# A change to a kernel

A Trainium2 kernel in raw Bass. Each change is traced through the code before it is run; then its result is given, and at the end why.

## The inputs

From the reference program:

~~~python
kernel_name = 'mk_xattn_ffn_d1_seqx_r8_1b0d84'
~~~

The reference program's inputs, by name, type and shape:

~~~text
x: float32 [64, 64, 256]
ctx_2048: float32 [64, 64, 256]
mask_BxSx4224_bf0: bool [64, 64, 528]
L0_xattn_wq: float32 [256, 256]
L0_xattn_wk: float32 [256, 256]
L0_xattn_wv: float32 [256, 256]
L0_xattn_wo: float32 [256, 256]
L0_ffn_router_weight: float32 [32, 256]
L0_ffn_w_gate: float32 [32, 256, 96]
L0_ffn_w_up: float32 [32, 256, 96]
L0_ffn_w_down: float32 [32, 96, 256]
L0_ffn_sw_gate: float32 [256, 512]
L0_ffn_sw_up: float32 [256, 512]
L0_ffn_sw_down: float32 [512, 256]
L0_ffn_sgate_w: float32 [256, 1]
~~~

## The kernel

This version passes the check below. Parts that the changes do not touch are left out, as marked.

~~~python
from contextlib import ExitStack
import numpy as np
import concourse.bass as bass
from concourse import mybir
ALU = mybir.AluOpType
ACT = mybir.ActivationFunctionType
AXIS = mybir.AxisListType
F32 = mybir.dt.float32
F32R = mybir.dt.float32r
BF16 = mybir.dt.bfloat16
F16 = mybir.dt.float16
I32 = mybir.dt.int32
U32 = mybir.dt.uint32
P = 128
D = 256
DC = D // P
SEQ = 64
EXPERTS = 32
# ... lines 19 to 24 stand in the diff
RING = 6
BLOCK_SCATTERS = 2 * TOP
def build_xattn_moe(nc, x, ctx, ctx_t, wq_t, wk_t, wv_t, wo_t, router_t, w_gate_up, w_down,
                    sw_gate_up, sw_down, sent, returned, out):
# ... lines 29 to 35 stand in the diff
    FB = FS // P
    EARLY = 3
# ... lines 38 to 49 stand in the diff
            return stack.enter_context(nc.sbuf_tensor(name, shape, dt))
        def sem(name):
# ... lines 52 to 61 left out
        hnt = sb("hnt", [P, DC, tokens])
        w_gu = sb("w_gu", [P, DC, EXPERTS, 2 * F])
# ... lines 64 to 68 left out
        arena = sb("arena", [P, 8192])
        w_dn = arena[0:F, 0:EXPERTS * D].rearrange("f (e d) -> f e d", e=EXPERTS)
# ... lines 71 to 86 left out
        arena2 = sb("arena2", [P, 4096])
        w_hi = [by_chunk(w_hi_all, n) for n in range(4)]
# ... lines 89 to 104 stand in the diff
        moments = sb("moments", [P, 2, 2])
        rstd = sb("rstd", [P, 2])
# ... lines 107 to 118 left out
        gate_den = sb("gate_den", [P, tiles])
# ... lines 120 to 127 left out
        before = sb("before", [P, P], F16)
        ones_h = sb("ones_h", [P, P], F16)
        onehot = sb("onehot", [P, 2, TOP, EXPERTS], F16)
        chosen = [sb(f"chosen{n}", [P, 2, EXPERTS], F16) for n in range(2)]
# ... lines 132 to 154 stand in the diff
        back = sb("back", [P, slot_tiles], I32)
        psum = [stack.enter_context(nc.psum_tensor(f"bank{i}", [P, 512], F32)) for i in range(8)]
        b_t, b_q, b_k, b_v, b_s, b_p, b_o, b_y = psum
# ... lines 158 to 165 stand in the diff
        gate_banks, up_banks, sum_banks = (b_q, b_s), (b_v, b_k), (b_y, b_o)
        S = {n: sem(n) for n in (
            "consts", "dve_consts", "no_rows", "shared_w", "expert_w", "down_w",
# ... lines 169 to 175 left out
            "onehot_ready", "chosen_ready", "taken_ready", "pos_psum", "pos_read", "slot_ready",
# ... lines 177 to 182 stand in the diff
        w_in = [sem(f"{w}_in") for w in ("wq", "wk", "wv", "wo", "router")]
# ... lines 184 to 186 left out
        rows_sent = [sem(f"rows_sent{u}") for u in range(RING)]
        tile_in = [sem(f"tile_in{u}") for u in range(RING)]
        down_sent = [sem(f"down_sent{u}") for u in range(DOWNS)]
        picked_in = [sem(f"picked_in{u}") for u in range(YR)]
        AMID, BEHIND = EARLY, EARLY + 1
        POOL_CONSTS = 17
        IDENT_MADE = 5
# ... lines 194 to 200 stand in the diff
        def there(b):
            return 0 <= b < blocks
# ... lines 203 to 210 stand in the diff
        assert len(TURNS) == groups - BEHIND and sum(map(sum, TURNS)) == tiles // 2
        def weighed_by(g, f):
            done = sum(map(sum, TURNS[:max(g - BEHIND, 0)]))
            return done + (sum(TURNS[g - BEHIND][:f + 1]) if g >= BEHIND else 0)
        block = stack.enter_context(nc.Block())
        @block.sync
        def _(sp):
            def load_x(b):
                u, n = b % 2, b // 2
                if n > 0:
                    sp.wait_ge(x_in[u], 16 * n)
                sp.dma_start(resid[:, 2 * b:2 * b + 2, :], x_v[:, 2 * b:2 * b + 2, :]) \
                    .then_inc(x_in[u], 16)
            def load_ctx_t(b):
                wait(sp, "scores_psum", b - 1)
                sp.dma_start(ctxt_sb[b % 2], ctx_t_v[:, :, 256 * b:256 * b + 256]) \
                    .then_inc(ctxt_in[b % 2], 16)
            def load_ctx(b):
                wait(sp, "o_psum", b - 1)
                sp.dma_start(ctx_sb[b % 2], ctx_v[:, 2 * b:2 * b + 2, :]).then_inc(ctx_in[b % 2], 16)
            load_x(0)
            for n in range(-2, blocks):
# ... lines 233 to 238 left out
                if n == 0:
                    sp.wait_ge(S["consts"], POOL_CONSTS)
                    sp.dma_start(sent_head, no_row.unsqueeze(1).broadcast_to([P, EXPERTS, ROW])) \
                        .then_inc(S["no_rows"], 16)
                if n in (3, 4):
                    c = n - 3
                    sp.dma_start(ws_gu[:, c, :], sw_gate_up[:, c, :]).then_inc(S["shared_w"], 16)
                if n == 5:
                    sp.dma_start(ws_d[:, :, :], sw_down).then_inc(S["shared_w"], 16)
                if n >= 0:
                    e = EXPERTS // blocks
                    sp.dma_start(w_gu[:, :, e * n:e * n + e, :], w_gate_up[:, :, e * n:e * n + e, :]) \
# ... lines 251 to 271 stand in the diff
            for i in range(tiles // 2):
                wait(sp, "pick_step", 2 * TOP * (i - YR + 1))
                sp.dma_start(picked[i % YR], returned_v[:, 2 * i:2 * i + 2, :, :]) \
                    .then_inc(picked_in[i % YR], 16)
            sp.wait_ge(S["pick_step"], TOP * tiles)
            for t in range(tiles - GT, tiles):
                sp.wait_ge(S["shared_added"], t + 1)
                sp.dma_start(out_v[:, t, :], tile_of(t)).then_inc(S["out_done"], 16)
            sp.wait_ge(S["out_done"], 16 * (groups - 1 + GT))
        @block.gpsimd
        def _(pool):
# ... lines 283 to 285 left out
            pool.memset(upto[:, :], 1.0).then_inc(c, 1)
# ... lines 287 to 309 left out
            pool.memset(ones_e[:, :], 1.0).then_inc(c, 1)
# ... lines 311 to 323 left out
            def number(b):
# ... lines 325 to 380 left out
        def _(act):
# ... lines 382 to 395 left out
            for n in range(-1, blocks + 2):
# ... lines 397 to 424 left out
                if there(n - 1):
                    wait(act, "y_psum", n - 1)
                    wait(act, "o_psum", n)
                    act.copy(ot_hi.rearrange("p c t -> p (c t)"), b_o[:, :]).then_inc(S["ot_ready"], 1)
                if there(n + 1):
                    wait(act, "k_psum", n + 2)
                    act.copy(kt.rearrange("p c t -> p (c t)"), b_k[:, :]).then_inc(S["kt_ready"], 1)
                if there(n - 2):
                    b = n - 2
                    wait(act, "hnt_psum", b + 1)
                    act.copy(hnt[:, :, 256 * b:256 * b + 256],
                             b_t[:, :].rearrange("p (c t) -> p c t", c=DC)).then_inc(S["hnt_ready"], 1)
# ... lines 437 to 442 left out
                if there(n - 2):
                    b = n - 2
                    wait(act, "logits_psum", b + 1)
                    act.copy(logits[:, 2 * b:2 * b + 2, :], logit_view).then_inc(S["logits_ready"], 1)
            shared_silu(0, 3)
            act.wait_ge(S["route_dve"], MARK["diffs"])
# ... lines 449 to 454 left out
            def expert_gt(pair):
                wait(act, "gu_psum", pair - 1)
                wait(act, "gt_psum", pair + 1)
                act.copy(gt[pair % 2].rearrange("p s c q -> p (s c q)"), gt_banks[pair % 2][:, :]) \
                    .then_inc(S["gt_ready"], 1)
            def expert_silu(pair):
                wait(act, "act_et_psum", pair - 1)
# ... lines 462 to 473 stand in the diff
                    act.activation(act_t[:, k // 2, :], b_s[:, :], ACT.Silu).then_inc(S["silu_ready"], 1)
            def store(g):
                act.wait_ge(S["pick_step"], TOP * GT * (g + 1))
                act.wait_ge(S["shared_added"], GT * (g + 1))
# ... lines 478 to 491 left out
        def _(pe):
# ... lines 493 to 499 left out
            def three_products(out_view, column, stationary, moving, late_sem=None, count=0):
                terms = [(0, 0), (0, 1), (1, 0)] if column else [(0, 0), (1, 0), (0, 1)]
                for n, (s_part, m_part) in enumerate(terms):
                    if n == 2 and late_sem is not None:
# ... lines 504 to 508 left out
            def shared_products(g, f, bank, first_column, done):
                at = first_column + P * f
# ... lines 511 to 545 left out
            for n in range(-1, blocks + 3):
# ... lines 547 to 557 left out
                if there(n):
# ... lines 559 to 564 left out
                    for j in range(2):
                        for c in range(DC):
                            for h in range(2):
                                at = P * j + SEQ * h
                                last = pe.matmul(scores[SEQ * h:SEQ * h + SEQ, j, :, SEQ * h:SEQ * h + SEQ],
                                                 qt[:, c, at:at + SEQ], keys_of[u][:, :, c, at:at + SEQ],
                                                 start=(c == 0), stop=(c == DC - 1),
                                                 tile_position=(0, SEQ * h))
                    last.then_inc(S["scores_psum"], 1)
                if there(n - 1):
# ... lines 575 to 577 left out
                    for j in range(2):
                        for s in range(2):
                            at = 256 * j + P * s
# ... lines 581 to 590 left out
                if there(n - 1):
# ... lines 592 to 596 left out
                    for c in range(DC):
                        for j in range(2):
                            at = 256 * c + P * j
# ... lines 600 to 637 left out
                if there(n - 2):
# ... lines 639 to 642 left out
                    for j in range(2):
                        at = 256 * b + P * j
# ... lines 645 to 648 left out
                if there(n - 3):
# ... lines 650 to 653 left out
                    wait(pe, "qt_ready", min(n + 2, blocks))
                    wait(pe, "silu_ready", n - blocks + 2 if (n - blocks) % 2 else n - blocks + 1)
# ... lines 656 to 660 left out
            wait(pe, "taken_ready", 2 * blocks)
# ... lines 662 to 664 left out
            for g in range(1, EARLY):
                for f in range(FB):
# ... lines 667 to 686 stand in the diff
                        at = 256 * s + P * c
                        last = pe.transpose(gt_banks[pair % 2][:, at:at + P],
                                            rows[:, u, s, P * c:P * c + P], ident[:, :])
# ... lines 690 to 697 stand in the diff
                return values
# ... lines 699 to 709 stand in the diff
                wait(pe, "act_et_ready", pair)
                for s in range(2):
                    last = pe.transpose(b_v[0:F, P * s:P * s + P],
                                        act_e[pair % 2][:, s, :], ident[:, :])
                last.then_inc(S["act_et_psum"], 1)
# ... lines 715 to 724 stand in the diff
                if t >= 0:
                    wait(pe, "shared_act", FB * g + FB)
                    wait(pe, "shared_added", GT * g + t)
                    for f in range(FB):
# ... lines 729 to 731 left out
                elif k % 2 == 0:
                    wait(pe, "shared_psum", g)
                    wait(pe, "silu_ready", FB * g + f)
                    wait(pe, "shared_act", FB * g + f)
                    shared_products(g, f, b_s, 0, "sg_psum")
                else:
                    wait(pe, "silu_ready", FB * g + f + 1)
# ... lines 739 to 743 left out
            pe.wait_ge(S["shared_added"], GT * EARLY)
            for pair in range(pairs):
# ... lines 746 to 751 left out
                if ahead:
# ... lines 753 to 763 stand in the diff
            shared_gate(BEHIND, 1)
            expert_down(pairs - 1, e[pairs - 1])
            shared_up(BEHIND, 0)
            pe.wait_ge(S["down_ready"], pairs - 1)
            shared_up(BEHIND, 1)
            pe.wait_ge(S["down_ready"], pairs)
# ... lines 770 to 774 left out
        def _(dve):
# ... lines 776 to 795 left out
            def shared_mul(g, f):
                wait(dve, "silu_ready", FB * g + f + 1)
                wait(dve, "su_psum", FB * g + f + 1)
# ... lines 799 to 808 left out
            for n in range(-2, blocks + 3):
# ... lines 810 to 910 left out
                if there(n - 3):
                    b = n - 3
                    wait(dve, "pos_read", b + 1)
                    with nc.allow_low_precision(reason="one whole number and zeros"):
                        dve.tensor_reduce(slot[:, 2 * b:2 * b + 2, :], slot_prod[:, :, :, :], AXIS.X,
                                          ALU.add).then_inc(S["slot_ready"], 1)
# ... lines 917 to 926 left out
            made = [0]
            def made_by(ins, mark=None):
                ins.then_inc(S["route_dve"], 1)
                made[0] += 1
                if mark is not None:
                    assert MARK[mark] == made[0], (mark, made[0])
                return made[0]
            def after(count):
                dve.wait_ge(S["route_dve"], count)
            made_by(dve.tensor_tensor(top_diff[:, :, :], top_val[:, :, 0:TOP],
                                      top_val[:, :, 0:1].broadcast_to([P, tiles, TOP]), ALU.subtract),
# ... lines 938 to 985 stand in the diff
            after(n)
            n = made_by(dve.reciprocal(shared_gate[:, :], gate_den[:, :]))
            made_by(dve.reciprocal(top_sum[:, :], top_sum[:, :]), "gate_den")
            after(made[0])
            made_by(dve.tensor_tensor(combine[:, :, :], combine[:, :, :],
                                      top_sum[:, :].unsqueeze(2).broadcast_to([P, tiles, TOP]),
                                      ALU.mult))
            shared_add(0)
            for g in range(1, EARLY):
                for f in range(2 if g == 1 else 0, FB):
# ... lines 996 to 1011 stand in the diff
                u = pair % DOWNS
                if pair >= DOWNS:
                    dve.wait_ge(down_sent[u], 32 * (pair // DOWNS))
                wait(dve, "down_psum", pair + 1)
                dve.tensor_copy(down_e[u].rearrange("p s d -> p (s d)"), down_banks[pair % 2][:, :]) \
                    .then_inc(S["down_ready"], 1)
            def back_of(half, step):
                u = 2 * half % RING
                first = 4 * half
# ... lines 1021 to 1027 stand in the diff
                                      .broadcast_to([P, 4, TOP]), ALU.is_equal) \
                        .then_inc(S["meant_ready"], 1)
                if step == 1:
                    wait(dve, "meant_ready", half + 1)
                    wait(dve, "back_ready", half)
                    dve.tensor_tensor(meant_no[:, :, :], meant[:, :, :], meta[:, :, TOP:2 * TOP],
                                      ALU.mult).then_inc(S["meant_no_ready"], 1)
                if step == 2:
                    wait(dve, "meant_no_ready", half + 1)
                    dve.tensor_reduce(back_to[:, :], meant_no[:, :, :], AXIS.X, ALU.add) \
                        .then_inc(S["back_to_ready"], 1)
                if step == 3:
                    wait(dve, "back_to_ready", half + 1)
                    dve.tensor_tensor(back[:, first:first + 4], back_to[:, :],
                                      slot_no[:, first:first + 4], ALU.max) \
                        .then_inc(S["back_ready"], 1)
            def unit_add(t):
                wait(dve, "unit_psum", t + 1)
# ... lines 1046 to 1057 stand in the diff
                    expert_act_copy(pair - 1)
# ... lines 1059 to 1064 stand in the diff
                    wait(dve, "silu_ready", FB * AMID + f + 1)
                    wait(dve, "su_psum", FB * AMID + f + 1)
                    dve.tensor_tensor(act_t[:, f, :], b_s[:, :], act_t[:, f, :], ALU.mult) \
# ... lines 1068 to 1075 stand in the diff
                wait(dve, "shared_added", GT * g)
                dve.wait_ge(picked_in[i % YR], 16 * (i // YR + 1))
                for k in range(TOP):
                    for j in range(2):
                        t = 2 * i + j
                        tile = tile_of(t)
                        if k > 0:
                            wait(dve, "pick_step", 2 * TOP * i + 2 * (k - 1) + j + 1)
# ... lines 1084 to 1087 left out
            for g in range(BEHIND, groups):
# ... lines 1089 to 1093 left out
                wait(dve, "pick_step", 2 * TOP * weighed)
                shared_add(g)
_OUT = ((64, 64, 256), "float32")
def kernel(x, ctx_2048, mask_BxSx4224_bf0, L0_xattn_wq, L0_xattn_wk, L0_xattn_wv, L0_xattn_wo,
# ... lines 1098 to 1106 left out
    experts, _, f = L0_ffn_w_gate.shape
# ... lines 1108 to 1124 left out
    nc = bacc.Bacc("TRN2", target_bir_lowering=False, num_devices=1)
# ... lines 1126 to 1132 stand in the diff
    r = run_bass_kernel_spmd(nc, [arrays], core_ids=[0])
    return r.results[0]["out"].reshape(_OUT[0])
~~~

## The check

Each version is built for the chip and then run in the instruction-level simulator with its race detector on. The run must end, and the outputs must be finite and agree with the reference within bounds. A version can fail by a data race, a semaphore race, a deadlock, NaN or inf, wrong values, a read of memory that it has not written, or a refusal by the build. The simulator fills memory that was never written with NaN and refuses most reads of bytes that still belong to an earlier tile.

## Change 1, to the kernel above

~~~diff
--- before.py
+++ after.py
@@ -19,6 +19,7 @@
 TOP = 4
 F = 96
 FS = 512
+QUARTER = 32
 EPS = 1e-5
 SCALE = 1.0 / 16.0
 ROW = D + 2 * TOP
@@ -29,7 +30,10 @@
     tokens = x.shape[0]
     tiles = tokens // P
     blocks = tiles // 2
-    slot_tiles = tokens * TOP // P + EXPERTS
+    slot_tiles = (tokens * TOP + QUARTER * EXPERTS) // P
+    whole_tiles = (tokens * TOP - (P - QUARTER) * EXPERTS) // P
+    mixed_tiles = slot_tiles - whole_tiles
+    columns = whole_tiles + 4 * mixed_tiles
     pairs = slot_tiles // 2
     groups = tokens // 512
     GT = 4
@@ -38,12 +42,15 @@
     SENT_A_STEP = 7
     DOWNS = 4
     YR = 4
+    FIRST_MIXED = 3
+    LEAD = 2 * FIRST_MIXED
     assert blocks >= RING and pairs % 4 == 0 and tokens * TOP == tiles * P * TOP
+    assert whole_tiles == LEAD + 3 * mixed_tiles + 2 and EARLY * 512 >= 4 * 2 * DC * F
     x_v = x.rearrange("(t p) d -> p t d", p=P)
     ctx_v = ctx.rearrange("(t p) d -> p t d", p=P)
     ctx_t_v = ctx_t.rearrange("(c p) t -> p c t", p=P)
     out_v = out.rearrange("(t p) d -> p t d", p=P)
-    sent_head = sent.rearrange("(e r) w -> r e w", r=tokens)[0:P]
+    sent_head = sent[0:EXPERTS * tokens].rearrange("(e r) w -> r e w", r=tokens)[0:P]
     returned_v = returned[P * slot_tiles:P * slot_tiles + tokens * TOP].rearrange("(t p k) d -> p t k d", p=P, k=TOP)
     with ExitStack() as stack:
         def sb(name, shape, dt=F32):
@@ -89,16 +96,20 @@
         w_lo = [by_chunk(w_lo_all, n) for n in range(4)]
         gt = [arena2[:, 512 * n:512 * n + 512].rearrange("p (s c q) -> p s c q", s=2, c=DC)
               for n in range(2)]
+        gu_copy = hnt[:, 0, 0:4 * DC * 2 * F].rearrange("p (q c f) -> p q c f", q=4, c=DC)
+        dn_copy = hnt[0:F, 1, 0:4 * D].rearrange("f (q d) -> f q d", q=4)
         down_e = [arena2[:, 1024 + 512 * n:1536 + 512 * n].rearrange("p (s d) -> p s d", s=2)
                   for n in range(DOWNS)]
         act_e = [arena2[:, 3072 + 192 * n:3264 + 192 * n].rearrange("p (s f) -> p s f", s=2)
                  for n in range(2)]
         tile_owner = arena2[:, 3712:3712 + slot_tiles]
-        tile_at = arena2[0:EXPERTS, 1024:1024 + slot_tiles]
-        tile_here = arena2[0:EXPERTS, 1024 + slot_tiles:1024 + 2 * slot_tiles]
-        tile_from = arena2[0:EXPERTS, 1536:1536 + slot_tiles]
-        tile_new = arena2[0:EXPERTS, 1536 + slot_tiles:1536 + 2 * slot_tiles]
-        tile_named = arena2[:, 2048:2048 + slot_tiles]
+        tile_at, tile_here, tile_from, tile_new, tile_no, mixed_at, mixed_here, mixed_new = (
+            arena2[0:EXPERTS, 1024 + columns * n:1024 + columns * n + columns] for n in range(8))
+        tile_named = arena2[:, 1024:1024 + columns]
+        row_of = arena2[:, 1024 + columns:1024 + 2 * columns].bitcast(I32)
+        expert_of = arena2[:, 1024 + 2 * columns:1024 + 3 * columns].bitcast(I32)
+        tile_row = arena[F:P, 0:columns].bitcast(I32)
+        tile_expert = arena[F:P, columns:2 * columns].bitcast(I32)
         rows = sb("rows", [P, RING, 2, ROW])
         no_row = rows[:, RING - 1, 0, :]
         stats = sb("stats", [P, 2, 6])
@@ -132,23 +143,23 @@
         taken = [sb(f"taken{n}", [P, 2, EXPERTS], F16) for n in range(2)]
         slot_prod = sb("slot_prod", [P, 2, TOP, EXPERTS])
         act_et = [arena2[0:F, 3456:3712].rearrange("p (s q) -> p s q", s=2),
-                  slot_prod[0:F, :, :, :].rearrange("p j k e -> p (j k e)").rearrange("p (s q) -> p s q", s=2)]
+                  slot_prod[0:F, :, :, :].rearrange("p j k e -> p (j k e)").rearrange("p (s q) -> p s q", s=2),
+                  hnt[0:F, 1, 4 * D:5 * D].rearrange("p (s q) -> p s q", s=2)]
         slot = sb("slot", [P, tiles, TOP], I32)
         upto = sb("upto", [EXPERTS, EXPERTS])
         ones_e = sb("ones_e", [EXPERTS, P])
         region = sb("region", [EXPERTS, 1])
         lane = sb("lane", [EXPERTS, 1])
         lanes_after = sb("lanes_after", [P, 1])
+        lanes_mixed = sb("lanes_mixed", [P, 1])
         slot_no = sb("slot_no", [P, slot_tiles])
         count_ci = sb("count_ci", [EXPERTS, 1], I32)
-        padded_ci = sb("padded_ci", [EXPERTS, 1], I32)
-        padded_c = sb("padded_c", [EXPERTS, 1])
-        last_c = sb("last_c", [EXPERTS, 1])
-        ends_c = sb("ends_c", [EXPERTS, 1])
-        starts_c = sb("starts_c", [EXPERTS, 1])
-        shift_c = sb("shift_c", [EXPERTS, 1])
-        tile_row = sb("tile_row", [P, slot_tiles], I32)
-        tile_expert = sb("tile_expert", [P, slot_tiles], I32)
+        padded_ci = sb("padded_ci", [EXPERTS, 2], I32)
+        padded_c = sb("padded_c", [EXPERTS, 2])
+        last_c = sb("last_c", [EXPERTS, 2])
+        ends_c = sb("ends_c", [EXPERTS, 2])
+        starts_c = sb("starts_c", [EXPERTS, 2])
+        shift_c = sb("shift_c", [EXPERTS, 2])
         meant = sb("meant", [P, 4, TOP])
         meant_no = sb("meant_no", [P, 4, TOP])
         back_to = sb("back_to", [P, 4])
@@ -158,8 +169,9 @@
         logit_view = b_p[:, 0:2 * (EXPERTS + 1)].rearrange("p (j e) -> p j e", j=2)
         pos_view = b_q[:, 0:2 * EXPERTS].rearrange("p (j e) -> p j e", j=2)
         count_view = b_p[0:EXPERTS, 400:401]
-        ends_view = b_p[0:EXPERTS, 404:405]
-        from_view, new_view = b_p[:, 0:slot_tiles], b_p[:, slot_tiles:2 * slot_tiles]
+        ends_view = b_p[0:EXPERTS, 404:406]
+        total_view = b_p[0:EXPERTS, 408:409]
+        from_view, new_view = b_p[:, 0:columns], b_p[:, columns:2 * columns]
         gt_banks = (b_t, b_p)
         gu_views = [bank[:, 0:4 * F].rearrange("p (s f) -> p s f", s=2) for bank in (b_q, b_o)]
         down_banks = (b_k, b_y)
@@ -177,6 +189,7 @@
             "count_psum", "ends_psum", "table_psum", "route_dve", "route_act", "tables_ready",
             "gt_psum", "gt_ready", "gu_psum", "gate_e_ready", "act_e_ready",
             "act_et_psum", "act_et_ready", "down_psum", "down_ready",
+            "gu_copied", "dn_copied_act", "dn_copied_dve",
             "meant_ready", "meant_no_ready", "back_to_ready", "back_ready",
             "sg_psum", "su_psum", "silu_ready", "shared_act", "shared_psum", "unit_psum", "shared_added",
             "pick_step", "out_done")}
@@ -194,7 +207,7 @@
         WARMING = 24
         WARMING_ON = 3
         DVE_CONSTS = 2
-        MARK = {"diffs": 1, "padded": 5, "from": 14, "gate_den": 18}
+        MARK = {"diffs": 1, "padded": 7, "from": 31, "gate_den": 35}
         def wait(eng, name, count):
             if count > 0:
                 eng.wait_ge(S[name], count)
@@ -203,8 +216,18 @@
         def tile_of(t):
             return resid[:, t, :]
         def unit_after(pair):
-            k = (pair - 4) // 6
-            return k if (pair - 4) % 6 == 0 and 0 <= k < 2 * FB + GT else None
+            k = (pair - 4) // 5
+            return k if (pair - 4) % 5 == 0 and 0 <= k < 2 * FB + GT else None
+        def mixed(pair):
+            return (pair - FIRST_MIXED) % 2 == 0 and 0 <= (pair - FIRST_MIXED) // 2 < mixed_tiles
+        def mixed_until(pair):
+            return min(max((pair - FIRST_MIXED) // 2 + 1, 0), mixed_tiles)
+        def column_of(pair):
+            return 2 * pair + 3 * mixed_until(pair - 1)
+        def tile_loads(pair):
+            return sum(5 if mixed(p) else 2 for p in range(pair % RING, pair + 1, RING))
+        def quarter(q):
+            return slice(QUARTER * q, QUARTER * q + QUARTER)
         def sums_until(g):
             return g - (1 if g > AMID else 0)
         TURNS = ((0, 1, 0, 3), (1, 1, 0, 3), (1, 1, 0, 2), (1, 1, 1, 0))
@@ -251,21 +274,23 @@
                         .then_inc(S["expert_w"], 16)
             sp.wait_ge(S["y_psum"], blocks)
             sp.dma_start(w_dn, w_down).then_inc(S["down_w"], 16)
-            sp.wait_ge(S["tables_ready"], 1)
+            sp.wait_ge(S["tables_ready"], 5)
             for u in range(RING):
                 sp.wait_ge(rows_sent[u], 16 * BLOCK_SCATTERS * len(range(u, blocks, RING)))
             for pair in range(pairs):
                 u = pair % RING
+                first, size = column_of(pair), QUARTER if mixed(pair) else P
                 _, at = nc.values_load_multi_w_load_instructions(
-                    tile_row[0:1, 2 * pair:2 * pair + 2], engines=[mybir.EngineType.SP],
-                    min_val=0, max_val=EXPERTS * tokens - P,
+                    tile_row[0:1, first:first + (5 if mixed(pair) else 2)], engines=[mybir.EngineType.SP],
+                    min_val=0, max_val=EXPERTS * tokens - size,
                     skip_runtime_bounds_check_because="a tile's first row is a row of an expert's "
                                                       "region, at most its count less a tile on")
                 wait(sp, "gt_psum", pair - RING + 1)
                 wait(sp, "back_ready", (pair - RING) // 2 + 1)
-                for s in range(2):
-                    sp.dma_start(rows[:, u, s, :], sent[bass.ds(at[s], P), :]) \
+                for q in range(P // size):
+                    sp.dma_start(rows[size * q:size * q + size, u, 0, :], sent[bass.ds(at[q], size), :]) \
                         .then_inc(tile_in[u], 16)
+                sp.dma_start(rows[:, u, 1, :], sent[bass.ds(at[P // size], P), :]).then_inc(tile_in[u], 16)
             sp.wait_ge(S["down_psum"], pairs)
             for u in range(DOWNS):
                 sp.wait_ge(down_sent[u], 32 * (pairs // DOWNS))
@@ -462,12 +487,47 @@
                 wait(act, "gu_psum", pair + 1)
                 act.activation(act_e[pair % 2], gu_views[pair % 2][:, :, 0:F], ACT.Silu) \
                     .then_inc(S["gate_e_ready"], 1)
+            copied_e = {}
+            def experts_to_copy(pair):
+                first = column_of(pair)
+                more = 7 if mixed(pair + 2) else 0
+                _, values = nc.values_load_multi_w_load_instructions(
+                    tile_expert[0:1, first:first + 4 + more], engines=[mybir.EngineType.Activation],
+                    min_val=0, max_val=EXPERTS - 1,
+                    skip_runtime_bounds_check_because="a tile's first row over the rows of a region "
+                                                      "is the number of an expert")
+                copied_e[pair], copied_e[pair + 2] = values[0:4], values[7:11]
+            def copy_gate_up(pair):
+                if pair == FIRST_MIXED:
+                    act.wait_ge(S["su_psum"], FB * EARLY)
+                    act.wait_ge(S["expert_w"], 16 * blocks)
+                wait(act, "gu_psum", pair - 1 if pair > FIRST_MIXED else 0)
+                for q in range(4):
+                    last = act.copy(gu_copy[:, q, :, :],
+                                    w_gu[:, :, bass.ds(copied_e[pair][q], 1), :]
+                                    .rearrange("p c e f -> p c (e f)"))
+                last.then_inc(S["gu_copied"], 1)
+            def copy_down(pair):
+                if pair == FIRST_MIXED:
+                    act.wait_ge(S["down_w"], 16)
+                wait(act, "down_psum", pair - 1 if pair > FIRST_MIXED else 0)
+                for q in (2, 3):
+                    last = act.copy(dn_copy[:, q, :], w_dn[:, bass.ds(copied_e[pair][q], 1), :]
+                                    .rearrange("f e d -> f (e d)"))
+                last.then_inc(S["dn_copied_act"], 1)
+            act.wait_ge(S["tables_ready"], 9)
             expert_gt(0)
             expert_gt(1)
             for pair in range(pairs):
                 expert_silu(pair)
                 if pair + 2 < pairs:
                     expert_gt(pair + 2)
+                if mixed(pair + 3) and (pair + 3 - FIRST_MIXED) % 4 == 0:
+                    experts_to_copy(pair + 3)
+                if mixed(pair + 2):
+                    copy_gate_up(pair + 2)
+                if mixed(pair - 2):
+                    copy_down(pair - 2)
                 k = unit_after(pair - 1)
                 if k is not None and k < 2 * FB and k % 2 == 0:
                     wait(act, "sg_psum", FB * AMID + k // 2 + 1)
@@ -667,20 +727,21 @@
                     shared_gate_up(g, f)
                     if g == 1 and f == 0:
                         pe.wait_ge(S["route_dve"], MARK["padded"])
-                        pe.matmul(ends_view, upto[:, :], padded_c[:, :], start=True, stop=True) \
-                            .then_inc(S["ends_psum"], 1)
+                        pe.matmul(ends_view, upto[:, :], padded_c[:, :], start=True, stop=True)
+                        pe.matmul(total_view, ones_e[:, 0:EXPERTS], padded_c[:, 0:1],
+                                  start=True, stop=True).then_inc(S["ends_psum"], 1)
                     if g == 1 and f == 1:
                         pe.wait_ge(S["route_dve"], MARK["from"])
                         pe.matmul(from_view, ones_e[:, :], tile_from, start=True, stop=True)
                         pe.matmul(new_view, ones_e[:, :], tile_new, start=True, stop=True) \
                             .then_inc(S["table_psum"], 1)
                 shared_down(g)
-            pe.wait_ge(S["tables_ready"], 4)
+            pe.wait_ge(S["tables_ready"], 10)
             pe.wait_ge(S["expert_w"], 16 * blocks)
             pe.wait_ge(S["down_w"], 16)
             def expert_transpose(pair, halves=(0, 1)):
                 u = pair % RING
-                pe.wait_ge(tile_in[u], 32 * (pair // RING + 1))
+                pe.wait_ge(tile_in[u], 16 * tile_loads(pair))
                 wait(pe, "gt_ready", pair - 1)
                 for s in halves:
                     for c in range(DC):
@@ -690,8 +751,9 @@
                 if 1 in halves:
                     last.then_inc(S["gt_psum"], 1)
             def experts_of(pair):
+                first = column_of(pair) + (4 if mixed(pair) else 0)
                 _, values = nc.values_load_multi_w_load_instructions(
-                    tile_expert[0:1, 2 * pair:2 * pair + 2], engines=[mybir.EngineType.PE],
+                    tile_expert[0:1, first:first + (1 if mixed(pair) else 2)], engines=[mybir.EngineType.PE],
                     min_val=0, max_val=EXPERTS - 1,
                     skip_runtime_bounds_check_because="a tile's first row over the rows of a region "
                                                       "is the number of an expert")
@@ -699,11 +761,21 @@
             def expert_up(pair, e):
                 wait(pe, "gt_ready", pair + 1)
                 wait(pe, "act_e_ready", pair - 1)
-                for s in range(2):
+                view, rows_t = gu_views[pair % 2], gt[pair % 2]
+                for s in (1, 0):
+                    if s == 0 and mixed(pair):
+                        wait(pe, "gu_copied", mixed_until(pair))
                     for c in range(DC):
-                        last = pe.matmul(gu_views[pair % 2][:, s, :], gt[pair % 2][:, s, c, :],
-                                         w_gu[:, c, bass.ds(e[s], 1), :].rearrange("p e f -> p (e f)"),
-                                         start=(c == 0), stop=(c == DC - 1))
+                        if s == 0 and mixed(pair):
+                            for q in range(4):
+                                last = pe.matmul(view[quarter(q), 0, :], rows_t[:, 0, c, quarter(q)],
+                                                 gu_copy[:, q, c, :], start=(c == 0), stop=(c == DC - 1),
+                                                 tile_position=(0, QUARTER * q))
+                        else:
+                            last = pe.matmul(view[:, s, :], rows_t[:, s, c, :],
+                                             w_gu[:, c, bass.ds(e[s - 2 + len(e)], 1), :]
+                                             .rearrange("p e f -> p (e f)"),
+                                             start=(c == 0), stop=(c == DC - 1))
                 last.then_inc(S["gu_psum"], 1)
             def expert_act_transpose(pair):
                 wait(pe, "act_e_ready", pair + 1)
@@ -715,10 +787,19 @@
             def expert_down(pair, e):
                 wait(pe, "down_ready", pair - 1)
                 wait(pe, "act_et_ready", pair + 1)
+                bank, act = down_banks[pair % 2], act_et[pair % 3]
+                if mixed(pair):
+                    wait(pe, "dn_copied_act", mixed_until(pair))
+                    wait(pe, "dn_copied_dve", mixed_until(pair))
                 for s in range(2):
-                    last = pe.matmul(down_banks[pair % 2][:, 256 * s:256 * s + 256], act_et[pair % 2][:, s, :],
-                                     w_dn[:, bass.ds(e[s], 1), :].rearrange("p e d -> p (e d)"),
-                                     start=True, stop=True)
+                    if s == 0 and mixed(pair):
+                        for q in range(4):
+                            pe.matmul(bank[quarter(q), 0:D], act[:, 0, quarter(q)], dn_copy[:, q, :],
+                                      start=True, stop=True, tile_position=(0, QUARTER * q))
+                    else:
+                        last = pe.matmul(bank[:, D * s:D * s + D], act[:, s, :],
+                                         w_dn[:, bass.ds(e[s - 2 + len(e)], 1), :].rearrange("p e d -> p (e d)"),
+                                         start=True, stop=True)
                 last.then_inc(S["down_psum"], 1)
             def shared_unit(k):
                 g, f, t = AMID, k // 2, k - 2 * FB
@@ -753,11 +834,12 @@
                     expert_transpose(pair + 2, halves=(1,))
                 if pair + 1 < pairs:
                     expert_up(pair + 1, e[pair + 1])
-                if pair > 1:
-                    expert_down(pair - 2, e[pair - 2])
+                if pair > 2:
+                    expert_down(pair - 3, e[pair - 3])
                 if unit_after(pair) is not None:
                     shared_unit(unit_after(pair))
             expert_act_transpose(pairs - 1)
+            expert_down(pairs - 3, e[pairs - 3])
             pe.wait_ge(S["shared_added"], GT * BEHIND)
             shared_gate(BEHIND, 0)
             expert_down(pairs - 2, e[pairs - 2])
@@ -938,48 +1020,110 @@
                     "diffs")
             shared_mul(0, 3)
             dve.wait_ge(S["count_psum"], 1)
-            n = made_by(dve.tensor_scalar(count_ci[:, :], count_view, region[:, :], float(P - 1),
+            n = made_by(dve.tensor_scalar(count_ci[:, :], count_view, region[:, :], float(QUARTER - 1),
                                           ALU.subtract, ALU.add))
             after(n)
-            n = made_by(dve.tensor_scalar(padded_ci[:, :], count_ci[:, :], 7, 7, ALU.logical_shift_right,
+            made_by(dve.tensor_scalar(padded_ci[:, 0:1], count_ci[:, :], 7, 7, ALU.logical_shift_right,
+                                      ALU.logical_shift_left))
+            n = made_by(dve.tensor_scalar(padded_ci[:, 1:2], count_ci[:, :], 5, 5, ALU.logical_shift_right,
                                           ALU.logical_shift_left))
             after(n)
-            made_by(dve.tensor_scalar(last_c[:, :], count_view, float(P), region[:, :], ALU.subtract,
+            made_by(dve.tensor_scalar(last_c[:, 0:1], count_view, float(P), region[:, :], ALU.subtract,
                                       ALU.max))
-            made_by(dve.tensor_copy(padded_c[:, :], padded_ci[:, :]), "padded")
+            made_by(dve.tensor_copy(padded_c[:, 0:1], padded_ci[:, 0:1]))
+            made_by(dve.tensor_tensor(padded_c[:, 1:2], padded_ci[:, 1:2], padded_ci[:, 0:1],
+                                      ALU.subtract), "padded")
+            made_by(dve.tensor_scalar(last_c[:, 1:2], count_view, float(QUARTER), region[:, :],
+                                      ALU.subtract, ALU.max))
+            wide, narrow = slice(0, whole_tiles), slice(whole_tiles, columns)
+            made_by(dve.tensor_scalar(tile_no[:, wide], slot_no[0:EXPERTS, 0:whole_tiles], lane[:, :],
+                                      float(P * whole_tiles), ALU.subtract, ALU.subtract))
+            made_by(dve.tensor_scalar(tile_no[:, narrow], slot_no[0:EXPERTS, 0:4 * mixed_tiles], lane[:, :],
+                                      QUARTER / P, ALU.subtract, ALU.mult))
             dve.wait_ge(S["ends_psum"], 1)
-            n = made_by(dve.tensor_tensor(ends_c[:, :], ends_view, lane[:, :], ALU.add))
+            made_by(dve.tensor_scalar(ends_c[:, :], ends_view, float(P * whole_tiles), None, ALU.subtract))
+            after(made[0])
+            n = made_by(dve.tensor_tensor(ends_c[:, 1:2], ends_c[:, 1:2], total_view, ALU.add))
             after(n)
             n = made_by(dve.tensor_tensor(starts_c[:, :], ends_c[:, :], padded_c[:, :], ALU.subtract))
             after(n)
-            made_by(dve.tensor_tensor(shift_c[:, :], starts_c[:, :], region[:, :], ALU.subtract))
-            tile_no = slot_no[0:EXPERTS, :]
-            n = made_by(dve.tensor_scalar(tile_here, tile_no, starts_c[:, :], None, ALU.is_ge))
+            n = made_by(dve.tensor_scalar(shift_c[:, :], starts_c[:, :], region[:, :], None, ALU.subtract))
             after(n)
-            n = made_by(dve.tensor_scalar(tile_at, tile_no, shift_c[:, :], last_c[:, :],
-                                          ALU.subtract, ALU.min))
-            n = made_by(dve.scalar_tensor_tensor(tile_here, tile_no, ends_c[:, :], tile_here,
-                                                 ALU.is_lt, ALU.mult))
+            made_by(dve.tensor_tensor(shift_c[:, 1:2], shift_c[:, 1:2], padded_c[:, 0:1], ALU.subtract))
+            made_by(dve.tensor_scalar(tile_here, tile_no, starts_c[:, 0:1], None, ALU.is_ge))
+            n = made_by(dve.tensor_scalar(mixed_here[:, narrow], tile_no[:, narrow], starts_c[:, 1:2], None,
+                                          ALU.is_ge))
+            after(n)
+            made_by(dve.tensor_scalar(tile_at[:, wide], tile_no[:, wide], shift_c[:, 0:1], last_c[:, 0:1],
+                                      ALU.subtract, ALU.min))
+            made_by(dve.tensor_scalar(tile_at[:, narrow], tile_no[:, narrow], shift_c[:, 0:1], last_c[:, 1:2],
+                                      ALU.subtract, ALU.min))
+            made_by(dve.tensor_scalar(mixed_at[:, narrow], tile_no[:, narrow], shift_c[:, 1:2], last_c[:, 1:2],
+                                      ALU.subtract, ALU.min))
+            made_by(dve.scalar_tensor_tensor(tile_here, tile_no, ends_c[:, 0:1], tile_here,
+                                             ALU.is_lt, ALU.mult))
+            n = made_by(dve.scalar_tensor_tensor(mixed_here[:, narrow], tile_no[:, narrow], ends_c[:, 1:2],
+                                                 mixed_here[:, narrow], ALU.is_lt, ALU.mult))
             after(n)
             made_by(dve.tensor_tensor(tile_from, tile_at, tile_here, ALU.mult))
-            n = made_by(dve.scalar_tensor_tensor(tile_new, tile_at, shift_c[:, :], tile_no,
-                                                 ALU.add, ALU.subtract))
+            made_by(dve.scalar_tensor_tensor(tile_new, tile_at, shift_c[:, 0:1], tile_no,
+                                             ALU.add, ALU.subtract))
+            n = made_by(dve.scalar_tensor_tensor(mixed_new[:, narrow], mixed_at[:, narrow], shift_c[:, 1:2],
+                                                 tile_no[:, narrow], ALU.add, ALU.subtract))
             after(n)
-            made_by(dve.scalar_tensor_tensor(tile_new, tile_new, float(P), tile_here, ALU.add, ALU.mult),
+            made_by(dve.tensor_tensor(mixed_at[:, narrow], mixed_at[:, narrow], mixed_here[:, narrow], ALU.mult))
+            made_by(dve.scalar_tensor_tensor(tile_new[:, wide], tile_new[:, wide], float(P),
+                                             tile_here[:, wide], ALU.add, ALU.mult))
+            made_by(dve.scalar_tensor_tensor(tile_new[:, narrow], tile_new[:, narrow], float(QUARTER),
+                                             tile_here[:, narrow], ALU.add, ALU.mult))
+            n = made_by(dve.scalar_tensor_tensor(mixed_new[:, narrow], mixed_new[:, narrow], float(QUARTER),
+                                                 mixed_here[:, narrow], ALU.add, ALU.mult))
+            after(n)
+            made_by(dve.tensor_tensor(tile_from[:, narrow], tile_from[:, narrow], mixed_at[:, narrow], ALU.add))
+            made_by(dve.tensor_tensor(tile_new[:, narrow], tile_new[:, narrow], mixed_new[:, narrow], ALU.add),
                     "from")
             shared_mul(1, 0)
             shared_mul(1, 1)
             dve.wait_ge(S["table_psum"], 1)
-            dve.tensor_copy(tile_row[:, :], from_view).then_inc(S["tables_ready"], 1)
-            dve.wait_ge(S["tables_ready"], 1)
-            dve.tensor_scalar(tile_expert[:, :], tile_row[:, :], tokens.bit_length() - 1, None,
+            def in_place(table, lo, hi):
+                return table[:, lo:hi].rearrange("p (g s) -> p g s", g=mixed_tiles)
+            middle = slice(LEAD, LEAD + 3 * mixed_tiles)
+            turns = in_place(tile_row, LEAD, columns - 2)
+            dve.tensor_copy(row_of, from_view).then_inc(S["tables_ready"], 1)
+            dve.tensor_copy(tile_row[:, 0:LEAD], from_view[F:P, 0:LEAD]).then_inc(S["tables_ready"], 1)
+            dve.tensor_copy(turns[:, :, 0:4], in_place(from_view[F:P, :], whole_tiles, columns)) \
+                .then_inc(S["tables_ready"], 1)
+            dve.tensor_copy(turns[:, :, 4:7], in_place(from_view[F:P, :], middle.start, middle.stop)) \
+                .then_inc(S["tables_ready"], 1)
+            dve.tensor_copy(tile_row[:, columns - 2:columns], from_view[F:P, middle.stop:whole_tiles]) \
+                .then_inc(S["tables_ready"], 1)
+            for q in range(4):
+                last = dve.tensor_scalar(lanes_mixed[quarter(q), :], lanes_after[quarter(q), :],
+                                         float(QUARTER * q - F), None, ALU.add)
+            last.then_inc(S["tables_ready"], 1)
+            dve.wait_ge(S["tables_ready"], 5)
+            dve.tensor_scalar(expert_of, row_of, tokens.bit_length() - 1, None,
                               ALU.logical_shift_right).then_inc(S["tables_ready"], 1)
-            dve.wait_ge(S["tables_ready"], 2)
-            dve.tensor_scalar(tile_named, tile_expert[:, :], 1.0, None, ALU.add) \
+            dve.tensor_scalar(tile_expert, tile_row, tokens.bit_length() - 1, None,
+                              ALU.logical_shift_right).then_inc(S["tables_ready"], 1)
+            dve.wait_ge(S["tables_ready"], 7)
+            dve.tensor_scalar(tile_named, expert_of, 1.0, None, ALU.add) \
                 .then_inc(S["tables_ready"], 1)
-            dve.wait_ge(S["tables_ready"], 3)
-            dve.scalar_tensor_tensor(tile_owner, new_view, lanes_after[:, :], tile_named,
-                                     ALU.is_gt, ALU.mult).then_inc(S["tables_ready"], 1)
+            dve.wait_ge(S["tables_ready"], 9)
+            def owned(place, news, lanes, names):
+                return dve.scalar_tensor_tensor(place, news, lanes, names, ALU.is_gt, ALU.mult)
+            places = in_place(tile_owner, LEAD, slot_tiles - 2)
+            owned(tile_owner[:, 0:LEAD], new_view[:, 0:LEAD], lanes_after[:, :], tile_named[:, 0:LEAD])
+            owned(places[:, :, 1:4], in_place(new_view, middle.start, middle.stop), lanes_after[:, :],
+                  in_place(tile_named, middle.start, middle.stop))
+            owned(tile_owner[:, slot_tiles - 2:slot_tiles], new_view[:, middle.stop:whole_tiles],
+                  lanes_after[:, :], tile_named[:, middle.stop:whole_tiles])
+            for q in range(4):
+                last = owned(places[quarter(q), :, 0],
+                             in_place(new_view[quarter(q), :], whole_tiles, columns)[:, :, q],
+                             lanes_mixed[quarter(q), :],
+                             in_place(tile_named[quarter(q), :], whole_tiles, columns)[:, :, q])
+            last.then_inc(S["tables_ready"], 1)
             dve.wait_ge(S["route_act"], 2)
             made_by(dve.tensor_reduce(top_sum[:, :], combine[:, :, :], AXIS.X, ALU.add))
             n = made_by(dve.tensor_scalar(gate_den[:, :], gate_den[:, :], 1.0, None, ALU.add))
@@ -996,16 +1140,16 @@
                     shared_mul(g, f)
                 if g + 1 < EARLY:
                     shared_add(g)
-            dve.wait_ge(S["tables_ready"], 4)
+            dve.wait_ge(S["tables_ready"], 10)
             shared_add(EARLY - 1)
             def expert_act(pair):
                 wait(dve, "gate_e_ready", pair + 1)
                 dve.tensor_tensor(act_e[pair % 2], gu_views[pair % 2][:, :, F:2 * F], act_e[pair % 2],
                                   ALU.mult).then_inc(S["act_e_ready"], 1)
             def expert_act_copy(pair):
-                wait(dve, "down_psum", pair - 1)
+                wait(dve, "down_psum", pair - 2)
                 wait(dve, "act_et_psum", pair + 1)
-                dve.tensor_copy(act_et[pair % 2].rearrange("p s q -> p (s q)"),
+                dve.tensor_copy(act_et[pair % 3].rearrange("p s q -> p (s q)"),
                                 b_v[0:F, 0:2 * P]) \
                     .then_inc(S["act_et_ready"], 1)
             def expert_down_copy(pair):
@@ -1021,7 +1165,7 @@
                 meta = rows[:, u:u + 2, :, D:ROW].rearrange("p u s w -> p (u s) w")
                 if step == 0:
                     for v in range(2):
-                        dve.wait_ge(tile_in[u + v], 32 * ((2 * half + v) // RING + 1))
+                        dve.wait_ge(tile_in[u + v], 16 * tile_loads(2 * half + v))
                     wait(dve, "meant_no_ready", half)
                     dve.tensor_tensor(meant[:, :, :], meta[:, :, 0:TOP],
                                       tile_owner[:, first:first + 4].unsqueeze(2)
@@ -1046,12 +1190,30 @@
                 tile = tile_of(GT * AMID + t)
                 dve.scalar_tensor_tensor(tile, b_s[:, 0:256], shared_gate[:, GT * AMID + t:GT * AMID + t + 1],
                                          tile, ALU.mult, ALU.add).then_inc(S["shared_added"], 1)
+            copied_e = {}
+            def experts_to_copy(pair):
+                first = column_of(pair)
+                more = 7 if mixed(pair + 2) else 0
+                _, values = nc.values_load_multi_w_load_instructions(
+                    tile_expert[0:1, first:first + 2 + more], engines=[mybir.EngineType.DVE],
+                    min_val=0, max_val=EXPERTS - 1,
+                    skip_runtime_bounds_check_because="a tile's first row over the rows of a region "
+                                                      "is the number of an expert")
+                copied_e[pair], copied_e[pair + 2] = values[0:2], values[7:9]
+            def copy_down(pair):
+                if pair == FIRST_MIXED:
+                    dve.wait_ge(S["down_w"], 16)
+                wait(dve, "down_psum", pair - 1 if pair > FIRST_MIXED else 0)
+                for q in (0, 1):
+                    last = dve.tensor_copy(dn_copy[:, q, :], w_dn[:, bass.ds(copied_e[pair][q], 1), :]
+                                           .rearrange("f e d -> f (e d)"))
+                last.then_inc(S["dn_copied_dve"], 1)
             for pair in range(pairs):
                 expert_act(pair)
                 if pair % 2 == 0:
                     back_of(pair // 2, 0)
-                if pair > 2:
-                    expert_down_copy(pair - 3)
+                if pair > 3:
+                    expert_down_copy(pair - 4)
                 if pair % 2 == 0:
                     back_of(pair // 2, 1)
                 if pair > 0:
@@ -1059,6 +1221,10 @@
                 if pair % 2 == 0:
                     back_of(pair // 2, 2)
                     back_of(pair // 2, 3)
+                if mixed(pair - 2):
+                    if (pair - 2 - FIRST_MIXED) % 4 == 0:
+                        experts_to_copy(pair - 2)
+                    copy_down(pair - 2)
                 k = unit_after(pair - 1)
                 if k is not None and k < 2 * FB and k % 2 == 1:
                     f = k // 2
@@ -1068,8 +1234,9 @@
                         .then_inc(S["shared_act"], 1)
                 if k is not None and k >= 2 * FB:
                     unit_add(k - 2 * FB)
+            expert_down_copy(pairs - 4)
+            expert_act_copy(pairs - 1)
             expert_down_copy(pairs - 3)
-            expert_act_copy(pairs - 1)
             expert_down_copy(pairs - 2)
             expert_down_copy(pairs - 1)
             def weigh(i, g):
@@ -1126,7 +1293,7 @@
     args = {name: nc.dram_tensor(name, a.shape, mybir.dt.from_np(a.dtype), kind="ExternalInput").ap()
             for name, a in arrays.items()}
     tokens = xs.shape[0]
-    sent = nc.dram_tensor("sent", (EXPERTS * tokens, ROW), F32, kind="Internal").ap()
+    sent = nc.dram_tensor("sent", (EXPERTS * tokens + P, ROW), F32, kind="Internal").ap()
     returned = nc.dram_tensor("returned", (2 * tokens * TOP + EXPERTS * P, width), F32, kind="Internal").ap()
     out = nc.dram_tensor("out", (tokens, width), F32, kind="ExternalOutput").ap()
     build_xattn_moe(nc, **args, sent=sent, returned=returned, out=out)
~~~

### Trace

1. The diff in order.
- Constants: `QUARTER = 32`; `slot_tiles`, `whole_tiles`, `mixed_tiles`, `columns`; `LEAD`; one assert of two conditions; `sent_head` cut to the real rows.
- Buffers: `gu_copy`, `dn_copy` and a third `act_et` inside `hnt`; eight tables in `arena2` from column 1024; `tile_row`/`tile_expert` in `arena[F:P]`; two-column `padded_c`, `last_c`, `ends_c`, `starts_c`, `shift_c`; `lanes_mixed`.
- PSUM: `ends_view` two columns wide, `total_view` new, wider `from_view`/`new_view`, all in `b_p`.
- Semaphores: `gu_copied`, `dn_copied_act`, `dn_copied_dve`; new `MARK`s and `tables_ready` counts.
- SP: five loads for a mixed pair. ACT: expert copies. PE: total product, quarter products, downs three pairs late. DVE: longer routing chain, tables in turn order, copies, down copies four pairs late.
- `sent` grows by P rows.

2. Sizes. With 4096 tokens, `slot_tiles` = (16384+1024)/128 = 136, `whole_tiles` = (16384-3072)/128 = 104, `mixed_tiles` = 32, `columns` = 104+128 = 232, `pairs` = 68. The asserts give 68 % 4 = 0, 104 = 6+96+2 and 1536 >= 1536. Mixed pairs are 3, 5, ..., 65. The tables end at 1024+8*232 = 2880, below `act_e` at 3072. `tile_owner` is 3712:3848, after `act_et[0]`, which ends at 3712. `new_view` ends at 464 of 512 columns. All fit.

3. Do enough slots exist? Per expert, whole rows are floor128(count+31), at least count-96, so their sum is at least 13312 = 104*128: every wide slot is taken. Total padded rows are at most 16384+31*32 = 17376, below 17408. Surplus whole rows fall into narrow columns, since `tile_here` is also tested there. Wide numbers run -13312..-128 and narrow ones 0..4064, and `ends_c` subtracts 13312. The arithmetic agrees.

4. Column order. `column_of(3)` = 6, `column_of(4)` = 11, `column_of(5)` = 13, `column_of(67)` = 134+96 = 230. `turns` covers 6:230 = 32*7, with four quarters then three wholes; `places` covers 6:134 = 32*4. For quarter q, `lanes_mixed` = 127-p+32q-96 = 31-i, right for a size of 32. A clamped start is at most 131072-32, so a 128-row read stays inside the extended `sent`. Closed.

5. `MARK` counts: `count_ci` 2, `padded_ci` 3 and 4, `last_c` first column 5, `padded_c` 6 and 7, hence "padded" = 7. Then `last_c` second column 8, `tile_no` 9 and 10, `ends_c` 11 and 12, `starts_c` 13, `shift_c` 14 and 15, `tile_here` 16, `mixed_here` 17, up to "from" = 31 and "gate_den" = 35. All asserts hold.

6. Who touches `b_p` around mark 7? PE: `pe.wait_ge(S["route_dve"], MARK["padded"])`, then `pe.matmul(ends_view, ...)` into columns 404:406 and `total_view` at 408, partitions 0:32. DVE instruction 8, after the mark, is `made_by(dve.tensor_scalar(last_c[:, 1:2], count_view, float(QUARTER), ...` and reads `b_p[0:EXPERTS, 400:401]`: the same bank and the same quadrant. Does anything hold PE until 8 is done? Its wait is 7. Does anything hold 8 until PE is done? `dve.wait_ge(S["ends_psum"], 1)` comes after 8, 9 and 10. Neither side is ordered.
Before the change the only late read of `count_view` was number 4, ahead of the old mark 5. The bytes differ, but the Trainium skill's PSUM page says a TensorE write and a VectorE read of one bank and quadrant collide even at disjoint columns. `shared_gate_up(1, 0)`, ahead of the PE wait, may delay PE in practice, but it does not wait on instruction 8. This stands as a finding.

7. Other `b_p` uses. The table products wait for 31, after `ends_view` and `total_view` are read at 11 and 12. `gt_banks[1]` transposes wait for `tables_ready` 10, after the last `owned`. Closed.

8. `tables_ready`: five row copies make 1-5, lanes 6, `expert_of` 7, `tile_expert` 8, `tile_named` 9, owner 10. SP needs 5, ACT 9, PE 10. Only DVE increments it, and the skill calls its queue strict FIFO. `expert_of` overlaps `tile_from`, but `table_psum` is waited for first. Closed.

9. `hnt` reuse. `gu_copy` covers tokens 0:1536 of chunk 0. ACT waits for `su_psum` 12, so groups 0-2 are finished. `dn_copy` and `act_et[2]` use tokens 0:1280 of chunk 1; DVE's first such write, `act_et[2]`, waits for `act_et_psum` 3, later on PE than those products. Later groups read from 1536 up. Closed.

10. Copy turnover. For pair p `copy_gate_up` waits for `gu_psum` p-1, so up(p-2) is complete; `copy_down` waits for `down_psum` p-1, so down(p-2) is complete. `copied_e` is loaded on ACT at iterations 0, 4, ..., 60 for pairs 3/5, ..., 63/65, and indices 7:11 match `column_of(pair + 2)`. Closed.

11. Deadlock? At PE trip m, `expert_down(m-3)` needs ACT and DVE trips m-1. Those need up(m-1) from PE trip m-2, the transpose of rows m+1 from trip m-1, and `down_psum` m-4 from trip m-2. DVE's copy of `act_et` needs `down_psum` at most m-4 there. At the end, down(65) needs `down_ready` 64, met by copy 63 at DVE trip 67, and 32 copies, the last at trip 67. `expert_act_copy(67)` needs `down_psum` 65, met by down(64) in PE trip 67. The PE loop's opening is left out; no cycle shows in what is printed.

12. Quarter products. In `expert_up` each quarter's start clears only its own 32-partition quadrant, and s=1 is complete before s=0 clears its bits, which keeps data. `expert_down` products are single. Legal by the PSUM page.

13. `tile_in`: `tile_loads` sums 5 or 2 loads per slot use, times 16. Reuse waits for `gt_psum` and `back_ready`. Closed.

14. Weighing. Layout, counts and turnover hold. The one fault is the read of `count_view` moved past mark 7, unordered against the `ends_view` and `total_view` products in the same bank and quadrant. An ordering-based detector meets it on every schedule; a detector working by bytes or by actual time could let it through. The forecast is a PSUM bank conflict between DVE and PE.

Verdict before the run: it fails with a data race (chance of passing: 32 in 100).

### Result

The version failed with a data race.

~~~text
PsumBankConflict: PSUM bank conflict (core 0): PE WRITE(bank5) and the earlier DVE READ(bank5) both use PSUM bank 5, partitions 0-31, and nothing orders them: the earlier instruction is DVE instruction #482 and engine PE is only synchronized with DVE instructions through #481.
Prior Instruction I-13534 : DVE TensorScalarPtr out=[dt.float32@last_c_set+1:[[2, 32], [1, 1]]] in=[dt.float32@bank5_set+400:[[512, 32], [1, 1]], 32, dt.float32@region_set:[[1, 32], [1, 1]]] op0=AluOpType.subtract reverse0=False op1=AluOpType.max reverse1=False apply_transpose=False is_tensor_scalar_addr=False is_scalar_tensor_tensor=False is_tensor_tensor_scan=False negate_second_output=False  update:S[route_dve]++1
Current Instruction I-8282 :  PE Matmult wait:S[route_dve]>=7 out=[dt.float32@bank5_set+404:[[512, 32], [1, 2]]] in=[dt.float32@padded_c_set:[[2, 32], [1, 2]], dt.float32@upto_set:[[32, 32], [1, 32]]] start_tensor_calc=True stop_tensor_calc=True tile_size=(32, 32) tile_position=(0, 0) 
~~~

## Trying a fix

Step 6 found it. DVE #482 is the write of `last_c[:, 1:2]`, made number 8, reading bank5 column 400; PE's write at 404 waits only for `route_dve` 7, reached by #481. That read must precede the "padded" mark.

~~~diff
--- before.py
+++ after.py
@@ -208,5 +208,5 @@
         WARMING_ON = 3
         DVE_CONSTS = 2
-        MARK = {"diffs": 1, "padded": 7, "from": 31, "gate_den": 35}
+        MARK = {"diffs": 1, "padded": 8, "from": 31, "gate_den": 35}
         def wait(eng, name, count):
             if count > 0:
@@ -1031,9 +1031,9 @@
             made_by(dve.tensor_scalar(last_c[:, 0:1], count_view, float(P), region[:, :], ALU.subtract,
                                       ALU.max))
+            made_by(dve.tensor_scalar(last_c[:, 1:2], count_view, float(QUARTER), region[:, :],
+                                      ALU.subtract, ALU.max))
             made_by(dve.tensor_copy(padded_c[:, 0:1], padded_ci[:, 0:1]))
             made_by(dve.tensor_tensor(padded_c[:, 1:2], padded_ci[:, 1:2], padded_ci[:, 0:1],
                                       ALU.subtract), "padded")
-            made_by(dve.tensor_scalar(last_c[:, 1:2], count_view, float(QUARTER), region[:, :],
-                                      ALU.subtract, ALU.max))
             wide, narrow = slice(0, whole_tiles), slice(whole_tiles, columns)
             made_by(dve.tensor_scalar(tile_no[:, wide], slot_no[0:EXPERTS, 0:whole_tiles], lane[:, :],
~~~

Both reads of `count_view` into `last_c` become numbers 5 and 6, and `padded_c` takes 7 and 8. PE's wait for 8 then covers every read of column 400 and both columns it multiplies. The total stays the same, so "from" = 31 and "gate_den" = 35 hold, and DVE 9 and 10 touch no PSUM. The main risk is a second fault in the copies, quarter products or buffer reuse that this early stop hid. Chance of passing: 77 in 100.

The patched version passed the check.

The run confirms that the moved read and the mark of 8 satisfy the check, with "from" = 31 and "gate_den" = 35 unchanged; the patched version was not run on a chip. The patch cures the fault and gives up only that PE waits for one more DVE instruction. "That read must precede the "padded" mark" is too strong: putting the mark on that read as number 8, after both `padded_c` writes, would order it as well.

## Why change 1 failed

The deciding rule is in the Trainium skill's PSUM page: accesses by two engines have to be ordered by bank and quadrant, not by address. In the kernel before the change the last read of `count_view` was number 4, which fills `last_c`, ahead of mark 5, so the wait for that mark covered it.

On a chip, overlap of the two would raise `PSUM_COLLISION` and can return wrong read data (not run); `shared_gate_up` before the wait may change how often.

The trace in hindsight. Step 6 decided it, and the message bears it out. Recounting the marks (7, 31, 35), the sizes (136, 104, 232, 68) and the copy and down waits in steps 2 to 13 agrees with the printed code. The result also settles the doubt in step 14: for PSUM accesses by two engines the checker goes by bank, partitions and order, not by bytes. The pass of the patched version supports, for the simulator and these inputs, the layout, turnover and deadlock checks. Step 11 left the PE loop's opening open, as those lines are left out; step 3 took the values of `slot_no` and `lane`, and step 4 those of `lanes_after`, from lines not printed.

To carry over. When a chain marked for another engine gains instructions, list every read and write by the chain of the PSUM bank and quadrant that engine will write, whatever the columns, and check that each is either covered by what that engine waits on or held until its write is done.
